# A change to a kernel

A Trainium2 kernel in raw Bass. Each change is traced through the code before it is run; then its result is given, and at the end why.

## The inputs

The reference program's inputs, by name, type and shape:

~~~text
L0_attn_x: float32 [2, 2048, 256]
L0_attn_Wq: float32 [256, 256]
L0_attn_Wk: float32 [256, 256]
L0_attn_Wv: float32 [256, 256]
L0_attn_Wg: float32 [256, 256]
L0_attn_Wo: float32 [256, 256]
L0_attn_Wb: float32 [256, 16]
L0_attn_Wa: float32 [256, 16]
L0_attn_dt_bias: float32 [16]
L0_attn_A_log: float32 [16]
L0_attn_norm_w: float32 [16]
L0_ffn_w_gate: int32 [768, 256]
L0_ffn_w_up: int32 [768, 256]
L0_ffn_w_down: int32 [256, 768]
L1_attn_Lambda_real: float32 [128]
L1_attn_Lambda_imag: float32 [128]
L1_attn_C_real: float32 [256, 128]
L1_attn_C_imag: float32 [256, 128]
L1_attn_param_D: float32 [256]
L1_attn_gamma: float32 [256]
L1_attn_beta: float32 [256]
L1_ffn_weights: float32 [256, 256]
L1_ffn_scale: float32 [256]
L1_ffn_bias: float32 [256]
~~~

## The kernel

This version passes the check below. Parts that the changes do not touch are left out, as marked.

~~~python
from contextlib import ExitStack
import concourse.bass as bass
from concourse import mybir
F32 = mybir.dt.float32
F32R = mybir.dt.float32r
I32 = mybir.dt.int32
ALU = mybir.AluOpType
ACT = mybir.ActivationFunctionType
AX_X = mybir.AxisListType.X
P = 128
DM = 256
KD = DM // P
# ... lines 13 to 17 left out
NT = 32
TB = 16
NBLK = NT // BLK
# ... lines 21 to 38 left out
def bcast_mid(ap, n):
    return ap.unsqueeze(1).to_broadcast([ap.shape[0], n, ap.shape[1]])
# ... lines 41 to 46 left out
def build(nc, io):
    ctx = ExitStack()
    with ctx:
# ... lines 50 to 53 left out
        B = Box()
        B.io = io
        B.nc = nc
        B.psum = ctx.enter_context(nc.psum_tensor("psum", [P, 4096], F32))[:]
        B.bank = [B.psum[:, 512 * i:512 * i + 512] for i in range(8)]
        B.X_sb = sb("X", NT * DM)
        B.X = B.X_sb[:].rearrange("p (t d) -> p t d", t=NT)
        B.stats = sb("ln_stats", 6 * BLK)
        B.mean_var = sb("ln_mean_var", 2 * NT)
        B.MV = B.mean_var[:].rearrange("p (t two) -> p t two", two=2)
        B.rstd, B.shift = sb("ln_rstd", NT), sb("ln_shift", NT)
        B.minus_half = sb("minus_half", NT)
        B.consts = sb("consts", N_CONST)
        c = B.consts
        B.ident, B.upto, B.after, B.head_diag, B.flip = (c[:, i * P:(i + 1) * P] for i in range(5))
        B.seen, B.unseen = c[:, 5 * P:5 * P + 32], c[:, 5 * P + 32:5 * P + 64]
        B.parity, B.block_rows = c[:, 5 * P + 64:5 * P + 66], c[:, 5 * P + 66:5 * P + 70]
        B.pair_diag, B.row_group = c[:, 5 * P + 70:5 * P + 102], c[:, 5 * P + 102:6 * P + 102]
        B.qk_eps, B.o_eps = c[:, 6 * P + 102:6 * P + 103], c[:, 6 * P + 103:6 * P + 104]
        B.ident_sb, B.group_sb = sb("ident_r", P), sb("row_group_r", P)
        B.ident_r, B.group_r = (x[:].bitcast(F32R) for x in (B.ident_sb, B.group_sb))
        B.w_gate = sb("w_gate", KD * HID)
        B.w_up = sb("w_up", KD * HID)
        B.w_down = sb("w_down", MH * DM)
        B.w_bin = sb("w_bin", KD * DM)
        B.pow_re = sb("pow_re", P + 1)
        B.pow_im = sb("pow_im", P + 1)
        B.neg_pow_im = sb("neg_pow_im", P + 1)
        B.into_re = sb("into_re", P)
        B.into_im = sb("into_im", P)
        B.C_re = sb("C_re", DM)
        B.C_im = sb("C_im", DM)
        B.step_im_neg = sb("step_im_neg", 1)
        B.step_diag, B.step_diag_neg = sb("step_diag", P), sb("step_diag_neg", P)
        B.taps_dram = nc.dram_tensor("taps_scratch", (DM, 2 * P), F32, kind="Internal")
        B.P_dram = nc.dram_tensor("within_scratch", (NT, 65536), F32, kind="Internal")
        B.T_dram = nc.dram_tensor("inverse_scratch", (NT, 65536), F32, kind="Internal")
        B.xT_dram = nc.dram_tensor("turned_scratch", (KD, P * NT * P), F32, kind="Internal")
        B.g_dram = nc.dram_tensor("decay_scratch", (2, NT * NH * P), F32, kind="Internal")
        B.eg_dram = nc.dram_tensor("faded_scratch", (NT, NH * P), F32, kind="Internal")
        B.Kd_dram = nc.dram_tensor("key_scratch", (NT, P * DM), F32, kind="Internal")
        S = Box()
        S.phase = sem("phase_end")
        S.dve, S.pool, S.act = sem("dve_own"), sem("pool_own"), sem("act_own")
# ... lines 98 to 127 left out
        B.X2, B.MV2, B.rows = made["late"].X2, made["late"].MV2, made["late"].rows
        B.rstd2, B.shift2, B.U, B.N2 = made["late"].rstd2, made["late"].shift2, made["late"].U, made["late"].N2
# ... lines 130 to 133 left out
        B.gates_xn, B.ffn_xn, B.binary_xn = made["gates"].xn, made["ffn"].xn, made["binary"].xn
# ... lines 135 to 177 left out
    S.consts_in = sem("consts_in")
    S.x_in = [sem(f"x_in{b}") for b in range(NBLK)]
    S.raw_in = [sem(f"raw_in{i}") for i in range(4)]
    S.out = sem("out_done")
def first_memory(M, take):
    ffn_memory(M, take)
    M.raw = [take("raw_gate", KD * HID), take("raw_up", KD * HID), take("raw_down", MH * DM), take("raw_bin", KD * DM)]
def start_sync(e, B, M, S, run):
    io = B.io
    e.dma_start(B.consts[:], io["consts"]).then_inc(S.consts_in, 16)
    for b in range(NBLK):
        for q in range(4):
            rows = bass.AP(tensor=io["x"].tensor, offset=((q % 2) * 2048 + (q // 2) * 32 + BLK * b * 64) * DM, ap=[[DM, 32], [64 * DM, BLK], [1, DM]])
            e.dma_start(B.X[32 * q:32 * q + 32, BLK * b:BLK * b + BLK, :], rows).then_inc(S.x_in[b], 16)
# ... lines 192 to 221 left out
def first_stats(v, own, B, S, run, b, j):
    if run == 0 and j == 0:
        v.wait_ge(S.x_in[b], 64)
    i = tile_stats(v, own, B, B.X, B.MV, BLK * b + j)
# ... lines 226 to 231 left out
def row_factors(g, own, B, MV, t0, t1):
    rstd, shift = B.rstd[:, t0:t1], B.shift[:, t0:t1]
    g.tensor_scalar(shift, MV[:, t0:t1, 0], -1.0, None, ALU.mult)
    own.seq(g.tensor_scalar(rstd, MV[:, t0:t1, 1], 1e-5, None, ALU.add))
    own.seq(g.tensor_tensor(rstd, rstd, B.minus_half[:, t0:t1], ALU.pow))
    return g.tensor_tensor(shift, shift, rstd, ALU.mult)
def tile_stats(v, own, B, X, MV, t):
    s = B.stats[:, 6 * (t % BLK):6 * (t % BLK) + 6]
    own.seq(v.bn_stats(s, X[:, t, :]))
    return v.bn_aggr(MV[:, t, :], s)
def normalize(v, B, dst, X, MV, t):
    return v.tensor_scalar(dst, X[:, t, :], MV[:, t, 0:1], B.rstd[:, t:t + 1], ALU.subtract, ALU.mult)
def ffn_sems(S, sem):
    S.xn, S.xt_ps, S.xt_hi, S.xt_lo = sem("f_xn"), sem("f_xt_ps"), sem("f_xt_hi"), sem("f_xt_lo")
    S.gate_mm, S.up_mm, S.silu = sem("f_gate_mm"), sem("f_up_mm"), sem("f_silu")
    S.hid, S.hid_hi, S.hid_lo = sem("f_hid"), sem("f_hid_hi"), sem("f_hid_lo")
    S.out_mm, S.x_new = sem("f_out_mm"), sem("f_x_new")
    S.f_stats, S.f_rstd, S.f_done, S.w_ready = sem("f_stats"), sem("f_rstd"), sem("f_done"), sem("f_w_ready")
    S.f_new = sem("f_new")
def ffn_memory(M, take):
    M.xn = take("xn", BLK * DM)
    M.XT = [[[take(f"XT{s}{hl}{k}", 512) for k in range(KD)] for hl in range(2)] for s in range(2)]
    M.H = [[take(f"H{s}{hl}", MH * 512) for hl in range(2)] for s in range(2)]
    M.silu = [take(f"silu{i}", 512) for i in range(3)]
    M.hid = [take(f"hid{i}", 512) for i in range(3)]
# ... lines 257 to 318 left out
def ffn_scalar(a, own, B, M, S, run):
    blocks = 0 if run == 0 else NBLK
    base = MH * blocks
    def rows(b):
# ... lines 323 to 327 left out
        block_rows(a, B, B.X, M.xn, b).then_inc(S.xn, 1)
# ... lines 329 to 341 left out
    for b in range(2):
        a.wait_ge(S.f_new, blocks + b + 1)
        if run == 0:
# ... lines 345 to 347 left out
            block_rows(a, B, B.X, B.gates_xn[b], b).then_inc(S.a_xn, 1)
        else:
            block_rows(a, B, B.X, B.binary_xn[b], b).then_inc(S.b_xn, 1)
def ffn_vector(v, own, B, M, S, run):
# ... lines 352 to 358 left out
    def gate_up(b, m):
        n = MH * b + m
        v.wait_ge(S.silu, base + n + 1)
        v.wait_ge(S.up_mm, base + n + 1)
        if n >= 3:
            v.wait_ge(S.hid_lo, base + n - 2)
        v.tensor_tensor(M.hid[n % 3], M.silu[n % 3], B.bank[2 + n % 2][:], ALU.mult).then_inc(S.hid, 1)
        v.wait_ge(S.hid, base + n + 1)
        if b >= 2 and m == 0:
            v.wait_ge(S.out_mm, tiles + BLK * (b - 1))
        v.tensor_copy(M.H[b % 2][0][:, m * 512:(m + 1) * 512].bitcast(F32R), M.hid[n % 3]).then_inc(S.hid_hi, 1)
        if m >= 2 and b + AHEAD < NBLK:
            first_stats(v, own, B, S, run, b + AHEAD, m - 2)
        if run == 0 and n == MH * (NBLK - 2):
            v.wait_ge(S.raw_in[3], 16)
            own.seq(v.tensor_scalar(M.raw[3], M.raw[3], 0.0, 2.0, ALU.is_ge, ALU.mult))
            v.tensor_scalar(B.w_bin[:], M.raw[3], -1.0, None, ALU.add)
    def down(b):
        for j in range(BLK):
            t = BLK * b + j
            v.wait_ge(S.out_mm, tiles + t + 1)
            v.scalar_tensor_tensor(out=B.X[:, t, :], in0=B.bank[6 + t % 2][:, 0:DM], scalar=0.5 / (127.0 * 127.0),
                                   in1=B.X[:, t, :], op0=ALU.mult, op1=ALU.add).then_inc(S.x_new, 1)
            v.wait_ge(S.x_new, tiles + t + 1)
            i = tile_stats(v, own, B, B.X, B.MV, t)
        i.then_inc(S.f_done, 1)
    ffn_order(gate_up, nothing, turn, down)
def ffn_gpsimd(g, own, B, M, S, run):
    blocks = 0 if run == 0 else NBLK
    base = MH * blocks
    def new_factors(b):
        g.wait_ge(S.f_done, blocks + b + 1)
        row_factors(g, own, B, B.MV, BLK * b, BLK * b + BLK).then_inc(S.f_new, 1)
    def gate_up(b, m):
        n = MH * b + m
        hi, lo = (M.H[b % 2][hl][:, m * 512:(m + 1) * 512] for hl in range(2))
        g.wait_ge(S.hid_hi, base + n + 1)
        g.tensor_tensor(lo.bitcast(F32R), M.hid[n % 3], hi, ALU.subtract).then_inc(S.hid_lo, 1)
        if m == 1 and b + 2 < NBLK:
            first_factors(g, own, B, S, run, b + 2)
        if m == MH - 1 and b > 0:
            new_factors(b - 1)
    ffn_order(gate_up, nothing, nothing, nothing)
    new_factors(NBLK - 1)
def scaled_rows(a, B, X, dst, t):
    return a.activation(dst, X[:, t, :], ACT.Identity, bias=B.shift[:, t:t + 1], scale=B.rstd[:, t:t + 1])
def block_rows(a, B, X, dst, b):
    for j in range(BLK):
        i = scaled_rows(a, B, X, dst[:, j * DM:(j + 1) * DM], BLK * b + j)
    return i
STATS_LAG, ROOT_LAG, ROWS_LAG, FLIP_LAG = 2, 3, 4, 5
FLIPPED = 2 * (NBLK - FLIP_LAG)
def two(ap):
    return ap.rearrange("p (q d) -> p q d", q=2)
def both_of(ap, k):
    return ap[:, k:NT:TB, :]
def moved_stats(v, own, B, S, b):
    v.wait_ge(S.late_in[b], 64 + 128)
    for t in (2 * b, 2 * b + 1, TB + 2 * b, TB + 2 * b + 1):
        i = tile_stats(v, own, B, B.X2, B.MV2, t)
    i.then_inc(S.m_stats, 1)
def moved_factors(g, own, B, S, b):
    mean, var = (B.MV2[:, :, i].rearrange("p (q t) -> p q t", q=2)[:, :, 2 * b:2 * b + 2] for i in range(2))
    rstd, shift, half = (x.rearrange("p (q t) -> p q t", q=2)[:, :, 2 * b:2 * b + 2] for x in (B.rstd2, B.shift2, B.minus_half[:]))
    g.wait_ge(S.m_stats, b + 1)
    g.tensor_scalar(shift, mean, -1.0, None, ALU.mult)
    own.seq(g.tensor_scalar(rstd, var, 1e-5, None, ALU.add))
    own.seq(g.tensor_tensor(rstd, rstd, half, ALU.pow))
    g.tensor_tensor(shift, shift, rstd, ALU.mult).then_inc(S.m_rstd, 1)
def input_rows(a, B, S, k):
    a.wait_ge(S.m_rstd, k // 2 + 1)
    if k >= 2:
        a.wait_ge(S.n_flip, k - 1)
    for q in range(2):
        t = q * TB + k
        i = a.activation(B.N2[k % 2][:, q * DM:(q + 1) * DM], B.X2[:, t, :], ACT.Identity, bias=B.shift2[:, t:t + 1], scale=B.rstd2[:, t:t + 1])
    i.then_inc(S.n_xn, 1)
def input_flip(pe, B, S, k):
    pe.wait_ge(S.n_xn, k + 1)
    if k >= 2:
        pe.wait_ge(S.n_gamma, k - 1)
    pe.matmul(B.bank[6 + k % 2][:], B.flip, B.N2[k % 2], start=True, stop=True).then_inc(S.n_flip, 1)
# ... lines 441 to 450 stand in the diff
    S.b_clip, S.b_x, S.b_weights, S.rows_in = sem("b_clip"), sem("b_x"), sem("b_weights"), sem("rows_in")
    S.late_in = S.x_in
def late_memory(M, take):
    M.X2 = take("X", NT * DM).rearrange("p (t d) -> p t d", t=NT)
    M.MV2 = take("mean_var", 2 * NT).rearrange("p (t two) -> p t two", two=2)
    M.rstd2, M.shift2 = take("rstd", NT), take("shift", NT)
    M.U = take("U", NT * DM).rearrange("p (t d) -> p t d", t=NT)
    M.N2 = [take(f"N2{i}", 2 * DM) for i in range(2)]
    M.rows = [take(f"{n}_row", DM) for n in ("scale", "bias", "gamma", "beta")]
def binary_memory(M, take):
    M.Y = [take(f"Y{i}", 2 * DM) for i in range(4)]
    M.xn = [take(f"xn{i}", BLK * DM) for i in range(2)]
    M.XT = [[take(f"XT{s}{k}", 512) for k in range(KD)] for s in range(3)]
def binary_tensor(pe, B, M, S, run):
    blocks, pairs = run * NBLK, run * NT // 2
    def turn(b):
        pe.wait_ge(S.b_xn, blocks + b + 1)
        for k in range(KD):
            if blocks + b > 0:
                pe.wait_ge(S.b_xt, 2 * (blocks + b - 1) + k + 1)
            for j in range(BLK):
                i = pe.transpose(B.bank[4 + k][:, j * P:(j + 1) * P], M.xn[b % 2][:, j * DM + k * P:j * DM + (k + 1) * P], B.ident)
            i.then_inc(S.b_xt_ps, 1)
    def project(b):
        pe.wait_ge(S.b_xt, 2 * (blocks + b) + 2)
        pe.wait_ge(S.b_weights, 1)
        for h in range(2):
            p = 2 * b + h
            if p >= 4:
                pe.wait_ge(S.b_clip, pairs + p - 3)
            o = B.bank[p % 4]
            for j in range(2):
                for k in range(KD):
                    i = pe.matmul(o[:, j * DM:(j + 1) * DM], M.XT[b % 3][k][:, (2 * h + j) * P:(2 * h + j + 1) * P],
                                  B.w_bin[:, k * DM:(k + 1) * DM], start=(k == 0), stop=(k == KD - 1))
            i.then_inc(S.b_mm, 1)
    turn(0)
    turn(1)
    for b in range(NBLK):
        if run == 0 and b >= FLIP_LAG:
            input_flip(pe, B, S, 2 * (b - FLIP_LAG))
            input_flip(pe, B, S, 2 * (b - FLIP_LAG) + 1)
        project(b)
        if b + 2 < NBLK:
            turn(b + 2)
def binary_scalar(a, own, B, M, S, run):
    blocks, pairs = run * NBLK, run * NT // 2
    X = B.X if run == 0 else B.X2
    def norm(b):
        if run == 1:
            a.wait_ge(S.b_rstd, b + 1)
        block_rows(a, B, X, M.xn[b % 2], b).then_inc(S.b_xn, 1)
    def keep(b):
        for k in range(KD):
            a.wait_ge(S.b_xt_ps, 2 * (blocks + b) + k + 1)
            if b >= 3:
                a.wait_ge(S.b_mm, pairs + 2 * (b - 2))
            a.activation(M.XT[b % 3][k], B.bank[4 + k][:], ACT.Copy).then_inc(S.b_xt, 1)
    if run == 1:
        norm(0)
        norm(1)
    for b in range(NBLK):
        keep(b)
        if b + 2 < NBLK:
            norm(b + 2)
        if run == 0 and b >= ROWS_LAG:
            input_rows(a, B, S, 2 * (b - ROWS_LAG))
            input_rows(a, B, S, 2 * (b - ROWS_LAG) + 1)
def binary_vector(v, own, B, M, S, run):
    pairs = run * NT // 2
    def stats(b):
        for t in range(BLK * b, BLK * b + BLK):
            i = tile_stats(v, own, B, B.X2, B.MV2, t)
        i.then_inc(S.b_stats, 1)
    def weights():
        scale_row, bias_row = B.rows[0], B.rows[1]
        v.wait_ge(S.rows_in, 64)
        for k in range(KD):
            w = B.w_bin[:, k * DM:(k + 1) * DM]
            i = v.scalar_tensor_tensor(out=w, in0=w, scalar=0.5, in1=scale_row, op0=ALU.mult, op1=ALU.mult)
        i.then_inc(S.b_weights, 1)
        own.seq(v.tensor_scalar(bias_row, bias_row, 0.5, None, ALU.mult))
    def clip(b):
        for p in (2 * b, 2 * b + 1):
            v.wait_ge(S.b_mm, pairs + p + 1)
            if p >= 4:
                v.wait_ge(S.b_x, pairs + p - 3)
            y = M.Y[p % 4]
# ... lines 539 to 544 stand in the diff
        for b in range(3):
            stats(b)
    for b in range(NBLK):
        if run == 1 and b + 3 < NBLK:
            stats(b + 3)
# ... lines 550 to 556 stand in the diff
    X = B.X if run == 0 else B.X2
    pairs = run * NT // 2
    def factors(b):
        g.wait_ge(S.b_stats, b + 1)
        row_factors(g, own, B, B.MV2, BLK * b, BLK * b + BLK).then_inc(S.b_rstd, 1)
    if run == 1:
        for b in range(3):
            factors(b)
    for b in range(NBLK):
        if run == 1 and b + 3 < NBLK:
# ... lines 567 to 579 stand in the diff
        for r, name in zip(B.rows, ("scale", "bias", "gamma", "beta")):
            e.dma_start(r, all_rows(B.io[name], DM)).then_inc(S.rows_in, 16)
        for b in range(NBLK):
            e.wait_ge(S.b_x, pairs + 2 * (b + 1))
            for q in range(4):
                for odd in range(2):
                    t, to = (q % 2) * TB + 2 * b, 64 * odd + 32 * (q // 2)
                    src = B.X[32 * q:32 * q + 32, BLK * b + odd:BLK * b + BLK:2, :]
                    e.dma_start(B.X2[to:to + 32, t:t + 2, :], src).then_inc(S.late_in[b], 16)
        return
    out = B.io["out"].rearrange("(t p) d -> p t d", p=P)
    for b in range(NBLK):
        e.wait_ge(S.b_x, pairs + 2 * (b + 1))
        e.dma_start(out[:, BLK * b:BLK * b + BLK, :], B.X2[:, BLK * b:BLK * b + BLK, :]).then_inc(S.out, 16)
def taps_sems(S, sem):
    S.lam_in = sem("lam_in")
    S.lam_curves, S.lam_parts, S.lam_mm = sem("lam_curves"), sem("lam_parts"), sem("lam_mm")
    S.taps_ready, S.taps_out = sem("taps_ready"), sem("taps_out")
def taps_memory(M, take):
    M.lam, M.Craw, M.work = take("lam", 2), take("Craw", 2 * DM), take("work", 24)
    M.tmp, M.ctmp = take("tmp", 2 * P), take("ctmp", 2 * DM)
def taps_load(e, B, M, S):
    io = B.io
    e.dma_start(M.lam[:, 0:1], io["lam_re"].rearrange("(n a) -> n a", a=1)).then_inc(S.lam_in, 16)
    e.dma_start(M.lam[:, 1:2], io["lam_im"].rearrange("(n a) -> n a", a=1)).then_inc(S.lam_in, 16)
    e.dma_start(M.Craw[:, 0:DM], io["C_re"]).then_inc(S.lam_in, 16)
    e.dma_start(M.Craw[:, DM:], io["C_im"]).then_inc(S.lam_in, 16)
    e.dma_start(M.work[:, 16:18], io["param_D"]).then_inc(S.lam_in, 16)
def taps_store(e, B, M, S):
    e.wait_ge(S.taps_ready, KD)
    e.dma_start(B.taps_dram.ap().rearrange("(k p) n -> p k n", p=P), M.taps).then_inc(S.taps_out, 16)
def taps_exponents(a, own, M, S):
    a.wait_ge(S.lam_in, 80)
    own.seq(a.activation(M.work[:, 0:2], M.lam, ACT.Exp))
    a.activation(M.work[:, 2:3], M.work[:, 0:1], ACT.Exp, scale=-1.0).then_inc(S.lam_curves, 1)
def taps_sines(a, M, S):
    a.wait_ge(S.lam_parts, 1)
    a.activation(M.work[:, 5:6], M.work[:, 4:5], ACT.Sin)
    a.activation(M.work[:, 6:7], M.work[:, 4:5], ACT.Sin, scale=0.5).then_inc(S.lam_curves, 1)
def taps_keep_powers(a, B, S):
    a.wait_ge(S.lam_mm, 1)
    a.activation(B.into_re[:], B.bank[6][:, 0:P], ACT.Copy)
    a.activation(B.into_im[:], B.bank[6][:, P:2 * P], ACT.Copy)
def taps_turn_powers(pe, B, S):
    pe.wait_ge(S.lam_parts, 2)
    pe.transpose(B.bank[6][:, 0:P], B.pow_re[:, 0:P], B.ident)
    pe.transpose(B.bank[6][:, P:2 * P], B.pow_im[:, 0:P], B.ident).then_inc(S.lam_mm, 1)
def taps_products(pe, B, S):
    pe.wait_ge(S.lam_parts, 3)
    for k in range(KD):
        o = B.bank[7][:, k * P:(k + 1) * P]
        pe.matmul(o, B.C_re[:, k * P:(k + 1) * P], B.pow_re[:, 0:P], start=True, stop=False)
        i = pe.matmul(o, B.C_im[:, k * P:(k + 1) * P], B.neg_pow_im[:, 0:P], start=False, stop=True)
    i.then_inc(S.lam_mm, 1)
def taps_angle(v, own, B, M, S):
    seq = own.seq
    def col(k):
        return M.work[:, k:k + 1]
    v.wait_ge(S.lam_curves, 1)
    seq(v.tensor_scalar(col(3), col(1), 1.0 / (TWO_PI_A + TWO_PI_B), ROUND, ALU.mult, ALU.add))
    seq(v.tensor_scalar(col(3), col(3), -ROUND, None, ALU.add))
    seq(v.scalar_tensor_tensor(out=col(4), in0=col(3), scalar=-TWO_PI_A, in1=col(1), op0=ALU.mult, op1=ALU.add))
    seq(v.scalar_tensor_tensor(out=col(4), in0=col(3), scalar=-TWO_PI_B, in1=col(4), op0=ALU.mult, op1=ALU.add))
    v.tensor_scalar(col(4), col(4), 3.1415925, -3.1415925, ALU.min, ALU.max).then_inc(S.lam_parts, 1)
    v.memset(B.pow_re[:, 0:1], 1.0)
    v.memset(B.pow_im[:, 0:1], 0.0)
    v.memset(M.taps, 0.0)
def taps_double(v, own, B, M, first, end):
    seq, w = own.seq, first
    while w < end:
        R, I = B.pow_re[:, 1:1 + w], B.pow_im[:, 1:1 + w]
        br, bi = B.pow_re[:, w:w + 1], B.pow_im[:, w:w + 1]
        v.tensor_scalar(M.tmp[:, 0:w], I, bi, None, ALU.mult)
        seq(v.tensor_scalar(M.tmp[:, P:P + w], I, br, None, ALU.mult))
        v.scalar_tensor_tensor(out=B.pow_re[:, 1 + w:1 + 2 * w], in0=R, scalar=br, in1=M.tmp[:, 0:w], op0=ALU.mult, op1=ALU.subtract)
        seq(v.scalar_tensor_tensor(out=B.pow_im[:, 1 + w:1 + 2 * w], in0=R, scalar=bi, in1=M.tmp[:, P:P + w], op0=ALU.mult, op1=ALU.add))
        w *= 2
def taps_first_powers(v, own, B, M, S):
    seq = own.seq
    def col(k):
# ... lines 660 to 662 left out
    seq(v.tensor_scalar(col(7), col(7), -2.0, 1.0, ALU.mult, ALU.add))
# ... lines 664 to 672 left out
def taps_weights(v, own, B, M, S):
# ... lines 674 to 676 left out
    seq(v.tensor_scalar(col(8), B.pow_re[:, 1:2], -1.0, None, ALU.add))
    v.tensor_tensor(col(9), col(0), col(0), ALU.mult)
    seq(v.tensor_tensor(col(10), col(1), col(1), ALU.mult))
    seq(v.tensor_tensor(col(9), col(9), col(10), ALU.add))
# ... lines 681 to 687 left out
    seq(v.tensor_tensor(col(14), col(11), col(12), ALU.add))
# ... lines 689 to 693 left out
    v.scalar_tensor_tensor(out=B.C_im[:], in0=M.Craw[:, 0:DM], scalar=col(14), in1=M.ctmp[:, DM:], op0=ALU.mult, op1=ALU.add).then_inc(S.lam_parts, 1)
def taps_keep(v, own, B, M, S):
    v.wait_ge(S.lam_in, 80)
    for k in range(KD):
        v.wait_ge(S.lam_mm, 2)
        own.seq(v.tensor_copy(M.taps[:, k, P:2 * P], B.bank[7][:, k * P:(k + 1) * P]))
        v.tensor_tensor(M.taps[:, k, P:P + 1], M.taps[:, k, P:P + 1], M.work[:, 16 + k:17 + k], ALU.add).then_inc(S.taps_ready, 1)
# ... lines 701 to 703 left out
    S.w_in, S.vec_in = sem("d_w_in"), sem("d_vec_in")
    S.a_xn, S.a_xn2, S.a_xt_ps, S.a_xt = sem("a_xn"), sem("a_xn2"), sem("a_xt_ps"), sem("a_xt")
    S.a_logit, S.a_rows, S.a_turned = sem("a_logit"), sem("a_rows"), sem("a_turned")
    S.a_neg, S.a_exp1, S.a_plus = sem("a_neg"), sem("a_exp1"), sem("a_plus")
    S.a_g, S.a_parts, S.a_faded = sem("a_g"), sem("a_parts"), sem("a_faded")
    S.a_g_ps, S.a_nb_ps, S.a_g_rows = sem("a_g_ps"), sem("a_nb_ps"), sem("a_g_rows")
    S.xt_out, S.g_out = [sem("xt_out0"), sem("xt_out1")], sem("g_out")
    S.a_ln, S.a_decay, S.a_cum, S.a_sum = sem("a_ln"), sem("a_decay"), sem("a_cum"), sem("a_sum")
    S.a_sums, S.a_last = sem("a_sums"), sem("a_last")
def shared_memory(M, take):
    M.w_in = take("w_in", KD * (QKVG + 2 * NH)).rearrange("p (k n) -> p k n", k=KD)
    M.w_out = take("w_out", KD * DM)
    M.nb = [take(f"nb{i}", NG) for i in range(2)]
    M.eg, M.bekd = take("eg", NG), take("bekd", NG)
    M.egl = take("egl", NT * 8)
    M.G = [take(f"G{i}", NH * SUB) for i in range(2)]
def gates_memory(M, take):
    M.xn = [take(f"xn{i}", BLK * DM) for i in range(2)]
    M.g_hiT, M.g_loT, M.egT = (take(n, NG) for n in ("g_hiT", "g_loT", "egT"))
    M.taps = take("taps", KD * 2 * P).rearrange("p (k n) -> p k n", k=KD)
    M.vec = take("vec", 2 * NH + 1)
    M.dt_row, M.A_row, M.nw_col = M.vec[:, 0:NH], M.vec[:, NH:2 * NH], M.vec[:, 2 * NH:]
    M.hexp = take("hexp", G2 * P)
    M.sums = take("sums", P)
# ... lines 728 to 816 left out
def gates_scalar(a, own, B, M, S, run):
    bank = B.bank
    def norm(b):
        a.wait_ge(S.a_xt_ps, 2 * (b - 1))
        for j in range(2):
            i = scaled_rows(a, B, B.X, M.xn[b % 2][:, j * DM:(j + 1) * DM], BLK * b + j)
# ... lines 823 to 869 left out
def gates_vector(v, own, B, M, S, run):
    bank, seq = B.bank, own.seq
    def norm(b):
        v.wait_ge(S.a_xt_ps, 2 * (b - 1))
        for j in range(2, BLK):
            i = normalize(v, B, M.xn[b % 2][:, j * DM:(j + 1) * DM], B.X, B.MV, BLK * b + j)
# ... lines 876 to 888 left out
    for hf in range(2):
# ... lines 890 to 893 left out
        v.tensor_tensor(half(w1[:, 0:NG]), src[:, :, :, NH:], M.dt_row.unsqueeze(1).unsqueeze(1).to_broadcast([P, 4, 4, NH]), ALU.add)
# ... lines 895 to 898 left out
    v.tensor_scalar(w2, w2, 1.0, None, ALU.add).then_inc(S.a_plus, 1)
    v.wait_ge(S.a_ln, 1)
    seq(v.scalar_tensor_tensor(out=w2[:, 0:NG], in0=w1[:, 0:NG], scalar=0.0, in1=w2[:, 0:NG], op0=ALU.max, op1=ALU.add))
    seq(v.tensor_scalar(w2[:, 0:NG], w2[:, 0:NG], -1.0, None, ALU.mult))
    v.tensor_tensor(M.adec.rearrange("p (t n) -> p t n", n=NH), w2[:, 0:NG].rearrange("p (t n) -> p t n", n=NH),
                    bcast_mid(M.A_row, NT), ALU.mult).then_inc(S.a_decay, 1)
# ... lines 905 to 913 left out
    v.tensor_tensor(w1[:, 0:NG], bank[1][:], M.lnb, ALU.add).then_inc(S.a_faded, 1)
# ... lines 915 to 919 left out
def gates_gpsimd(g, own, B, M, S, run):
    for G in M.G:
        for rows, src in ((slice(0, SUB), B.seen), (slice(SUB, 2 * SUB), B.unseen)):
            spread = bcast_mid(src[rows, :], NH)
# ... lines 924 to 1054 left out
def delta_tensor(pe, B, M, S, run):
# ... lines 1056 to 1126 left out
    def from_state(t, half):
# ... lines 1128 to 1135 left out
        X = M.S0[t % 2] if half == 0 else M.X1
        for s in range(2):
            q = 2 * half + s
            for g in range(G2):
                for r in range(4):
                    rows = slice(SUB * r, SUB * r + SUB)
                    i = pe.matmul(bank[6][rows, (2 * q + g) * SUB:(2 * q + g + 1) * SUB], M.WT[rows, g * P + SUB * q:g * P + SUB * q + SUB],
                                  X[rows, (2 * s + g) * SUB:(2 * s + g + 1) * SUB], start=False, stop=(s == 1 and g == 1), skip_group_check=True)
# ... lines 1144 to 1157 left out
    def outputs(t):
# ... lines 1159 to 1172 left out
        for g in range(G2):
            for q in range(4):
                X = M.wide[q // 2]
                i = pe.matmul(bank[5][SUB * q:SUB * q + SUB, g * P:(g + 1) * P], M.QgT[t % 7][:, g * P + SUB * q:g * P + SUB * q + SUB],
                              X[:, (2 * (q % 2) + g) * P:(2 * (q % 2) + g + 1) * P], start=False, stop=(g == G2 - 1), skip_group_check=True)
# ... lines 1178 to 1210 left out
def delta_scalar(a, own, B, M, S, run):
# ... lines 1212 to 1290 left out
    def widen(t, half):
# ... lines 1292 to 1299 left out
        X = M.S1 if half else M.S0[t % 2]
        for c in range(4):
            rows = slice(SUB * c, SUB * c + SUB)
            i = a.activation(states(M.wide[half])[rows, :, SUB * c:SUB * c + SUB], states(X)[rows, :, :], ACT.Copy)
# ... lines 1304 to 1346 left out
    block_rows(a, B, B.X, B.ffn_xn, 0).then_inc(S.xn, 1)
def delta_vector(v, own, B, M, S, run):
    bank, seq = B.bank, own.seq
    kk = (bank[2], bank[0])
    def sum_qk(t):
# ... lines 1352 to 1354 left out
        v.tensor_reduce(M.ssq, M.sq.rearrange("p (n d) -> p n d", d=HD), AX_X, ALU.add).then_inc(S.p_sum, 1)
# ... lines 1356 to 1390 left out
    def solve(n, first, end):
        for turn in range(first, end):
# ... lines 1393 to 1407 left out
            if j <= 2:
                c = 1 if second else 0
                v.wait_ge(S.i_step, solve_count(m, j - 1))
                i = v.scalar_tensor_tensor(out=R3[:, c, j + 1:], in0=R3[:, j, j + 1:], scalar=R3[:, c, j:j + 1], in1=R3[:, c, j + 1:],
                                           op0=ALU.mult, op1=ALU.add)
            elif n_after <= 2:
                c = SUB - 1 if second else j + 1
                v.wait_ge(S.i_step, solve_count(m, 2 * j - 3))
                i = v.scalar_tensor_tensor(out=R3[:, 0:j, c], in0=R3[:, 0:j, j], scalar=R3[:, j, c:c + 1], in1=R3[:, 0:j, c],
                                           op0=ALU.mult, op1=ALU.add)
            else:
                t3 = M.tmp[:, 0:j * n_after].rearrange("p (c i) -> p c i", c=j)
                v.wait_ge(S.i_step, solve_count(m, k))
                if second:
                    i = v.tensor_tensor(after, after, t3, ALU.add)
# ... lines 1423 to 1426 left out
    def own_heads(t, half):
# ... lines 1428 to 1430 left out
        v.tensor_tensor(states(M.Bm), states(bank[6][:, DM:DM + P]), bcast_mid(B.pair_diag, 4), ALU.mult).then_inc(S.s_bm, 1)
    def new_state(t, half):
# ... lines 1433 to 1438 left out
        else:
# ... lines 1440 to 1442 left out
            v.tensor_tensor(M.S0[(t + 1) % 2], M.E1, M.Bm, ALU.add).then_inc(S.s_x, 1)
    def sum_o(t):
# ... lines 1445 to 1447 left out
        v.tensor_reduce(M.o_ss, heads(M.o_sq), AX_X, ALU.add).then_inc(S.o_sum, 1)
# ... lines 1449 to 1452 left out
    def add_o(t):
        v.wait_ge(S.o_w, t + 1)
        v.tensor_tensor(B.X[:, t, :], bank[7][:, DM:], B.X[:, t, :], ALU.add).then_inc(S.o_x, 1)
    def new_stats(t):
        v.wait_ge(S.o_x, t + 1)
        tile_stats(v, own, B, B.X, B.MV, t)
# ... lines 1459 to 1486 left out
def delta_gpsimd(g, own, B, M, S, run):
# ... lines 1488 to 1518 left out
    def middle_state(t):
# ... lines 1520 to 1523 left out
        g.tensor_tensor(M.S1, M.E0, M.Bm, ALU.add).then_inc(S.s_1, 1)
# ... lines 1525 to 1553 left out
def space_sems(S, sem):
    S.n_xn, S.n_flip, S.n_gamma, S.n_u = sem("n_xn"), sem("n_flip"), sem("n_gamma"), sem("n_u")
# ... lines 1556 to 1564 left out
def inputs_in(k):
    return range(min(FLIPPED + 3 * k, TB), min(FLIPPED + 3 * k + 3, TB))
# ... lines 1567 to 1576 left out
def space_tensor(pe, B, M, S, run):
    bank = B.bank
    def product(i):
        if i == 0:
            pe.wait_ge(S.n_u, TB)
# ... lines 1582 to 1605 left out
    def into(k):
        pe.wait_ge(S.n_u, k + 1)
# ... lines 1608 to 1615 left out
            m.then_inc(S.st_mm, 1)
        taps(k - 1, 1)
    def turned(k):
        prev = M.S[(k + 1) % 2]
        pe.wait_ge(S.st_new, k)
        pe.matmul(bank[2 * (k % 2)][:], B.step_diag_neg[:], prev[1], start=False, stop=True)
        pe.matmul(bank[2 * (k % 2) + 1][:], B.step_diag[:], prev[0], start=False, stop=True).then_inc(S.st_mm, 1)
    def out(k):
        if k >= 2:
            pe.wait_ge(S.st_x, k - 1)
        pe.wait_ge(S.z_re, k)
        pe.matmul(bank[4][:], B.pow_re[:, 1:P + 1], M.Z[k % 2][0], start=True, stop=False)
        taps(k, 2)
        pe.wait_ge(S.z_im, k)
        pe.matmul(bank[4][:], B.neg_pow_im[:, 1:P + 1], M.Z[k % 2][1], start=False, stop=True).then_inc(S.st_y, 1)
        taps(k, 3)
    into(0)
    for k in range(TB):
        if 1 <= k < TB - 1:
            turned(k)
        for j in inputs_in(k):
            input_flip(pe, B, S, j)
        if k + 1 < TB - 1:
            into(k + 1)
        else:
            taps(k, 0)
            taps(k, 1)
        if k >= 1:
            out(k)
def space_scalar(a, own, B, M, S, run):
    for k in range(2 * (NBLK - ROWS_LAG), TB):
        input_rows(a, B, S, k)
    for i in range(NLOAD):
        a.wait_ge(S.h_mm, i + 1)
        if i >= 2:
            a.wait_ge(S.h_turn, i - 1)
        a.activation(M.rows[i % 2], B.bank[6][:], ACT.Copy).then_inc(S.h_rows, 1)
def space_vector(v, own, B, M, S, run):
    bank = B.bank
    lam_re, lam_im = B.pow_re[:, P:P + 1], B.pow_im[:, P:P + 1]
    C_re, C_im = bcast_mid(B.C_re[:], 2), bcast_mid(B.C_im[:], 2)
    def new_states(k):
        cur, prev = M.S[k % 2], M.S[(k + 1) % 2]
        v.wait_ge(S.st_mm, k + 1)
        re, im = bank[2 * (k % 2)][:], bank[2 * (k % 2) + 1][:]
        if k == 0:
            v.tensor_copy(cur[0], re)
            v.tensor_copy(cur[1], im).then_inc(S.st_new, 1)
            return
        v.scalar_tensor_tensor(out=cur[0], in0=prev[0], scalar=lam_re, in1=re, op0=ALU.mult, op1=ALU.add)
        v.scalar_tensor_tensor(out=cur[1], in0=prev[1], scalar=lam_re, in1=im, op0=ALU.mult, op1=ALU.add).then_inc(S.st_new, 1)
    def products(k):
        (re, im), z = M.S[(k + 1) % 2], M.Z[k % 2]
        v.wait_ge(S.st_new, k)
        if k >= 3:
            v.wait_ge(S.st_y, k - 2)
        v.tensor_tensor(two(z[0]), C_re, two(re), ALU.mult)
        v.tensor_tensor(two(M.W[0]), C_im, two(im), ALU.mult).then_inc(S.z_w, 1)
        v.tensor_tensor(two(z[1]), C_re, two(im), ALU.mult)
        v.wait_ge(S.z_w, 2 * k - 1)
        v.tensor_tensor(z[0], z[0], M.W[0], ALU.subtract).then_inc(S.z_re, 1)
        v.tensor_tensor(two(M.W[1]), C_im, two(re), ALU.mult).then_inc(S.z_w, 1)
        v.wait_ge(S.z_w, 2 * k)
        v.tensor_tensor(z[1], z[1], M.W[1], ALU.add).then_inc(S.z_im, 1)
    def add_within(i):
        xv = B.X2[:, :, i * CPG:(i + 1) * CPG]
        v.wait_ge(S.h_turn, i + 1)
        v.wait_ge(S.n_u, TB)
        v.tensor_tensor(xv, bank[5 + 2 * (i % 2)][:].rearrange("p (c t) -> p t c", t=NT), xv, ALU.add).then_inc(S.h_x, 1)
        v.wait_ge(S.h_x, i + 1)
    def add_between(k):
        x = both_of(B.X2, k)
        v.wait_ge(S.st_y, k)
        v.tensor_tensor(x, two(bank[4][:]), x, ALU.add).then_inc(S.st_x, 1)
        v.wait_ge(S.st_x, k)
    for k in range(TB):
        if k < TB - 1:
            new_states(k)
        if k >= 1:
            for i in loads_ended(k - 1):
# ... lines 1696 to 1701 stand in the diff
            moved_stats(v, own, B, S, NBLK - STATS_LAG + k)
        if k >= 1:
            add_between(k)
    for i in loads_ended(TB - 1):
        add_within(i)
def space_gpsimd(g, own, B, M, S, run):
# ... lines 1708 to 1715 stand in the diff
    same = (i[:, None] // SUB) == (i[None, :] // SUB)
    parts = [np.eye(P), (i[:, None] <= i[None, :]) & same, (i[:, None] > i[None, :]) & same,
             (i[:, None] // HD) == (i[None, :] // HD), np.eye(P)[::-1], (i % SUB)[:, None] <= j, -(2.0 ** 40) * ((i % SUB)[:, None] > j),
             (i // HD % 2)[:, None] == np.arange(2), (i // SUB)[:, None] == np.arange(4),
             (i // HD % 2)[:, None] == (j // HD)[None, :], (((i % 4)[:, None] == (i // SUB)[None, :]) & (i < 8)[:, None]) | (((i % SUB)[:, None] == (i % SUB)[None, :]) & (i // SUB == 1)[:, None]),
             np.full((P, 1), 1e-6), np.full((P, 1), HD * 1e-5)]
    return np.concatenate([np.asarray(p, np.float32) for p in parts], axis=1)
def head_rows():
    import numpy as np
    h, c = np.arange(P)[:, None], np.arange(G2 * P)[None, :]
    return (h == c // HD).astype(np.float32)
_RENAMED = {"w_gate": "L0_ffn_w_gate", "w_up": "L0_ffn_w_up", "w_down": "L0_ffn_w_down", "w_bin": "L1_ffn_weights",
            "scale": "L1_ffn_scale", "bias": "L1_ffn_bias", "gamma": "L1_attn_gamma", "beta": "L1_attn_beta",
            "lam_re": "L1_attn_Lambda_real", "lam_im": "L1_attn_Lambda_imag", "C_re": "L1_attn_C_real",
            "C_im": "L1_attn_C_imag", "param_D": "L1_attn_param_D", "Wq": "L0_attn_Wq", "Wk": "L0_attn_Wk",
            "Wv": "L0_attn_Wv", "Wg": "L0_attn_Wg", "Wo": "L0_attn_Wo", "Wb": "L0_attn_Wb", "Wa": "L0_attn_Wa",
            "dt_bias": "L0_attn_dt_bias", "A_log": "L0_attn_A_log", "norm_w": "L0_attn_norm_w"}
_TRANSPOSED = ("w_gate", "w_up", "w_down", "w_bin", "C_re", "C_im")
def kernel(_launch=None, **inputs):
    import numpy as np
    import concourse.bacc as bacc
    from concourse.bass_utils import run_bass_kernel_spmd as run
    nc = bacc.Bacc("TRN2", target_bir_lowering=False, num_devices=1)
    x = np.asarray(inputs["L0_attn_x"])
    B, L, D = x.shape
    arrays = {"x": np.ascontiguousarray(x.reshape(B * L, D)), "consts": constants(), "hexp": head_rows()}
    for name, full in _RENAMED.items():
        a = np.asarray(inputs[full])
        if name == "param_D":
            a = a.reshape(KD, P).T
        if name == "norm_w":
            a = np.tile(a, P // HD).reshape(P, 1)
        arrays[name] = np.ascontiguousarray(a.T if name in _TRANSPOSED else a)
    io = {n: nc.dram_tensor(f"in_{n}", a.shape, mybir.dt.from_np(a.dtype), kind="ExternalInput").ap()
          for n, a in arrays.items()}
    io["out"] = nc.dram_tensor("out", (B * L, D), F32, kind="ExternalOutput").ap()
    build(nc, io)
    ins = {f"in_{n}": a for n, a in arrays.items()}
    if _launch:
        return _launch(nc, ins)
    r = run(nc, [ins], core_ids=[0])
    return r.results[0]["out"].reshape(B, L, D)
~~~

## The check

Each version is built for the chip and then run in the instruction-level simulator with its race detector on. The run must end, and the outputs must be finite and agree with the reference within bounds. A version can fail by a data race, a semaphore race, a deadlock, NaN or inf, wrong values, a read of memory that it has not written, or a refusal by the build. The simulator fills memory that was never written with NaN and refuses most reads of bytes that still belong to an earlier tile.

## Change 1, to the kernel above

~~~diff
--- before.py
+++ after.py
@@ -441,10 +441,10 @@
 def input_strength(v, B, S, k):
     v.wait_ge(S.n_flip, k + 1)
     v.tensor_tensor(both_of(B.U, k), two(B.bank[6 + k % 2][:]), bcast_mid(B.rows[2], 2), ALU.mult).then_inc(S.n_gamma, 1)
-def input_offset(g, B, S, k):
+def input_offset(v, B, S, k):
     u = both_of(B.U, k)
-    g.wait_ge(S.n_gamma, k + 1)
-    g.tensor_tensor(u, u, bcast_mid(B.rows[3], 2), ALU.add).then_inc(S.n_u, 1)
+    v.wait_ge(S.n_gamma, k + 1)
+    v.tensor_tensor(u, u, bcast_mid(B.rows[3], 2), ALU.add).then_inc(S.n_u, 1)
 def binary_sems(S, sem):
     S.b_stats, S.b_rstd, S.m_stats, S.m_rstd = sem("b_stats"), sem("b_rstd"), sem("m_stats"), sem("m_rstd")
     S.b_xn, S.b_xt_ps, S.b_xt, S.b_mm = sem("b_xn"), sem("b_xt_ps"), sem("b_xt"), sem("b_mm")
@@ -539,6 +539,14 @@
             both = B.bank[p % 4].rearrange("p (j n) -> p j n", j=2)
             own.seq(v.tensor_tensor(y.rearrange("p (j n) -> p j n", j=2), both, bcast_mid(B.rows[1], 2), ALU.add))
             v.tensor_scalar(y, y, -50.0, 50.0, ALU.max, ALU.min).then_inc(S.b_clip, 1)
+    def add_x(b):
+        X = B.X if run == 0 else B.X2
+        if run == 1:
+            v.wait_ge(S.b_x, pairs + 2 * b)
+        for p in (2 * b, 2 * b + 1):
+            v.wait_ge(S.b_clip, pairs + p + 1)
+            x = X[:, 2 * p:2 * p + 2, :]
+            v.tensor_tensor(x, M.Y[p % 4].rearrange("p (j n) -> p j n", j=2), x, ALU.add).then_inc(S.b_x, 1)
     if run == 0:
         weights()
     else:
@@ -550,7 +558,11 @@
         if run == 0 and b >= FLIP_LAG:
             input_strength(v, B, S, 2 * (b - FLIP_LAG))
             input_strength(v, B, S, 2 * (b - FLIP_LAG) + 1)
+            input_offset(v, B, S, 2 * (b - FLIP_LAG))
+            input_offset(v, B, S, 2 * (b - FLIP_LAG) + 1)
         clip(b)
+        if run == 0 or b == NBLK - 1:
+            add_x(b)
         if run == 0 and b >= STATS_LAG:
             moved_stats(v, own, B, S, b - STATS_LAG)
 def binary_gpsimd(g, own, B, M, S, run):
@@ -567,13 +579,10 @@
             factors(b + 3)
         if run == 0 and b >= ROOT_LAG:
             moved_factors(g, own, B, S, b - ROOT_LAG)
-        for p in (2 * b, 2 * b + 1):
+        for p in (2 * b, 2 * b + 1) if run == 1 and b < NBLK - 1 else ():
             g.wait_ge(S.b_clip, pairs + p + 1)
             x = X[:, 2 * p:2 * p + 2, :]
             g.tensor_tensor(x, M.Y[p % 4].rearrange("p (j n) -> p j n", j=2), x, ALU.add).then_inc(S.b_x, 1)
-        if run == 0 and b >= FLIP_LAG:
-            input_offset(g, B, S, 2 * (b - FLIP_LAG))
-            input_offset(g, B, S, 2 * (b - FLIP_LAG) + 1)
 def binary_sync(e, B, M, S, run):
     pairs = run * NT // 2
     if run == 0:
@@ -1696,6 +1705,8 @@
                 add_within(i)
         for j in inputs_in(k):
             input_strength(v, B, S, j)
+        for j in inputs_in(k):
+            input_offset(v, B, S, j)
         if k < TB - 1:
             products(k + 1)
         if NBLK - STATS_LAG + k < NBLK:
@@ -1708,8 +1719,6 @@
     for k in range(TB):
         if NBLK - ROOT_LAG + k < NBLK:
             moved_factors(g, own, B, S, NBLK - ROOT_LAG + k)
-        for j in inputs_in(k):
-            input_offset(g, B, S, j)
 def constants():
     import numpy as np
     i, j = np.arange(P), np.arange(SUB)
~~~

### Trace

1. The diff, hunk by hunk.
 - `input_offset` issues on `v`: reads and writes `both_of(B.U, k)`, reads `B.rows[3]`, waits `n_gamma`, increments `n_u`.
 - New `add_x(b)` in `binary_vector`: waits `b_x` (run 1 only) and `b_clip`, reads `M.Y[p % 4]`, updates `B.X` or `B.X2`, increments `b_x`.
 - Vector loop: offsets follow strengths; `add_x(b)` follows `clip(b)` in run 0 and for the last block of run 1.
 - `binary_gpsimd`: adds remain only for run 1 with `b < NBLK - 1`; offsets are gone.
 - `space_vector`: an offset loop after the strength loop. `space_gpsimd`: offset loop gone.

2. Shapes and operands. `FLIPPED` and the 16 pairs per run fit `BLK` = 4 and `NBLK` = 8 (`2 * p` steps two tiles, two pairs per block, `NT` = 32). Both moved adds are fp32 `tensor_tensor` with all 128 partitions and every operand in SBUF, starting in the same quadrant. The form matches `add_within`'s X2 operand and the strength's broadcast, and no PSUM operand is added. The expression `(2 * b, 2 * b + 1) if ... else ()` is a valid iterable. `pairs` and `run` are in scope for `add_x`.

3. Does the Vector read `Y` before its own clip has landed? The Trainium skill (VectorE: DVE Perf Modes) states that the DRAIN after every DVE op does not protect a same-engine read after write and that a semaphore removes the stale read. `clip(0)` ends with `v.tensor_scalar(y, ...).then_inc(S.b_clip, 1)`; `add_x(0)` waits `b_clip` 1 before reading `Y[0]`, and 2 before `Y[1]`. In run 1, b = 7 waits 31 and 32. The wait `v.wait_ge(S.b_clip, pairs + p + 1)` closes it.

4. Is `Y` overwritten too early? In run 0, p = 4 waits `b_x` 1, and `add_x(0)` has already been issued with increments 1 and 2. For p = 15 the wait is 12; blocks 0 to 6 give 14. In run 1, p = 15 waits 28, supplied by gpsimd adds through pair 11. No slot is rewritten before its reader ends, and none of these waits depends on a later Vector instruction.

5. Are X accesses ordered? `add_x(b)` writes tiles 4b to 4b+3, which ScalarE reads in `block_rows`. Those reads raise `b_xn`, the transposes raise `b_xt_ps`, the copies raise `b_xt`, the products raise `b_mm`, and clip raises `b_clip`. Thus the add follows the ScalarE reads. The sync moves in run 0 wait `b_x` 2(b+1), so block 0 waits 2 and block 7 waits 16; the output stores wait 18 through 32. Each block is complete when its DMA starts.

6. Can two engines feed `b_x` in a racing way? Run 0 values 1 to 16 all come from Vector. Sync needs 16 before its block 7 moves, and `moved_stats(7)` in the space phase waits `late_in[7]` 192, so those increments and waits precede Vector's run 1 clips. GpSimd's first run 1 add waits `b_clip` 17, so value 17 comes after them. GpSimd gives 17 to 30 through b = 6. At b = 7 Vector executes `v.wait_ge(S.b_x, pairs + 2 * b)`, which is 30, before giving 31 and 32. Sync's wait for 30 can only be met by GpSimd's count, and its wait for 32 requires both final additions. The two producers hand over through a wait in both directions.

7. Run 1 progress. Vector at b = 6 issues clips 12 and 13, raising `b_clip` to 30. GpSimd b = 6 waits 29 and 30. Its factors for block 7 were issued at b = 4. Vector b = 7 clips need `b_x` 27 and 28, then `add_x(7)` needs 30. No GpSimd instruction needs the new final adds, so no cycle exists.

8. Run 0 progress. Vector b = 2 adds block 2, then `moved_stats(0)` waits for DMAs gated by `b_x` 2, already produced. GpSimd `moved_factors(0)` at b = 3 waits `m_stats` 1; ScalarE at b = 4 prepares rows 0 and 1; TensorE at b = 5 flips before `project(5)`. Vector b = 5 takes strengths 0 and 1, raises `n_gamma` to 2, and its offsets need 1 and 2. At b = 7 strengths 4 and 5 bring `n_gamma` to 6, and `n_u` also reaches 6. The removed GpSimd waits on `b_clip` do not expose `moved_factors`, whose inputs are gated by `m_stats`.

9. Is `rows[3]` loaded, and is `U` written before the offset? `weights()` waits `rows_in` 64, the full total of four DMAs of 16, before any run 0 loop work. The strength increments `n_gamma` on its own write, and `v.wait_ge(S.n_gamma, k + 1)` guards the in-place add for that k. Both bytes and completion are covered.

10. Space loop. `inputs_in` gives 6–8, 9–11, 12–14, 15 for k = 0 to 3, then nothing. At k = 0 the strengths raise `n_gamma` to 9, then offsets raise `n_u` to 9. TensorE `into(1)` needs 2; `into(2)` at k = 1 needs 3; `into(6)` at k = 5 needs 7. Flips wait only on `n_gamma`: flip 8 needs 7, raised by strength 6 before any offset. No flip waits for `n_u`.

11. Could Vector now wait on its own future `n_u`? `add_within` waits `n_u` 16 and stands ahead of the strengths in iteration k. `loads_ended` is in left-out lines. If it named a load by k = 3, the old code would stall as well, since the 16th `n_u` needed strength 15 from later in that same iteration. Offset 15 now sits directly behind that strength, so the first admissible `add_within` is k = 4, when 16 has been issued. The position relation is unchanged, and the old dependency itself closes the question.

12. Do X2 writes in the space phase lose an ordering that went through GpSimd? `n_u` 16 still implies `n_gamma` 16, `n_flip` 16 and `n_xn` 16, so all ScalarE reads of X2 precede `add_within`. `add_between(1)` follows strength 1, which waited for flip 1. TensorE reads of `U` still wait `n_u`. These chains survive the engine change.

13. Weighing. The riskiest new access is the final run 1 `add_x(7)`, where a second engine increments `b_x`; the wait for 30 closes it. The self-wait on `n_u` comes next and closes by step 11. The left-out phase handover is not altered by the diff. The forecast is a pass.

Verdict before the run: it passes the check (chance of passing: 91 in 100).

### Result

The version passed the check.

## Why change 1 passed

A near version failed with a semaphore race:

~~~text
SemaphoreRace: DVE (I-19365) increments semaphore 144:b_x from 30 to 31 and is not ordered after SP (I-21687)'s wait for it >= 30, which can be met by Pool (I-20489) (incremented it to 29), Pool (I-20491) (incremented it to 30) and also by Pool (I-20489) (incremented it to 29) and this update: on hardware the wait may pass after either.
~~~

From that version to this one:

~~~diff
--- before.py
+++ after.py
@@ -542,4 +542,6 @@
     def add_x(b):
         X = B.X if run == 0 else B.X2
+        if run == 1:
+            v.wait_ge(S.b_x, pairs + 2 * b)
         for p in (2 * b, 2 * b + 1):
             v.wait_ge(S.b_clip, pairs + p + 1)
~~~

In run 1 two engines raise `b_x`. GpSimd adds pairs 0 to 13, giving 17 to 30, and `add_x(7)` on Vector gives 31 and 32. Sync's store of block 6 waits for `pairs + 2 * (b + 1)` = 16 + 14 = 30. That count must mean that all 14 GpSimd adds have landed.

Vector's own clips do not ensure this: for pairs 14 and 15 they wait only for `b_x` 27 and 28. `b_clip` 31 and 32 come from Vector itself. The line that closes the gap is `v.wait_ge(S.b_x, pairs + 2 * b)`, which at b = 7 holds Vector until 30. All 14 GpSimd increments then precede its first one, so it cannot stand in for any of them.

The near version lacks only those two lines. Its message names this case: Sync's wait for 30 can be met by Pool (I-20489) and Pool (I-20491), or by Pool (I-20489) at 29 plus DVE (I-19365). In the second case block 6 could be stored before its last pair is added. The deciding rule comes from the message: a wait must not be met by different sets of increments. The code gives the counts. Run 0 avoids the question, because Vector alone raises `b_x` from 1 to 16. How the passing version behaves on a chip: not run.

The trace in hindsight. The forecast was right. Step 6 decided it: it placed GpSimd's increments at 17 to 30, quoted the Vector wait for 30 and placed 31 and 32 after it. Step 4 had the weaker 28 that makes this extra wait necessary. One sentence of step 10 is false as written: flips do not wait only on `n_gamma`, since `input_flip` also waits for `n_xn`. Its point stands, because no flip waits for `n_u`. Step 11 rested on the left-out `loads_ended`; its argument compares positions with the old code, and the pass shows that no stall occurred in the simulated run. The phase handover in step 13 was also left out, and the passing run settles it only for the checker.

To carry over. When the last increments of a shared counting semaphore move to another engine, check that the new producer, before its first increment, waits for the full count of the old one or is ordered after the consumer's wait, since a slot-reuse wait a few counts lower (28 here, against 30) does not keep a consumer's threshold unambiguous.
